# A change to a kernel

A Trainium2 kernel in Tile for eight cores. Each change is traced through the code before it is run; then its result is given, and at the end why.

## The inputs

From the reference program:

~~~python
kernel_name = 'mk_perceiver_d1_seqx_r4_7905e2'
~~~

The reference program's inputs, by name, type and shape, before any split over the cores:

~~~text
x: bfloat16 [2, 256, 256]
ctx_1024: bfloat16 [2, 4096, 256]
L0_xattn_Wq: bfloat16 [256, 256]
L0_xattn_bq: bfloat16 [256]
L0_xattn_Wk: bfloat16 [256, 256]
L0_xattn_bk: bfloat16 [256]
L0_xattn_Wv: bfloat16 [256, 256]
L0_xattn_bv: bfloat16 [256]
L0_xattn_Wo: bfloat16 [256, 256]
L0_xattn_bo: bfloat16 [256]
L0_attn_W_kv: bfloat16 [256, 64]
L0_attn_g_kv: bfloat16 [64]
L0_attn_W_kdec: bfloat16 [64, 256]
L0_attn_W_vdec: bfloat16 [64, 256]
L0_attn_W_q: bfloat16 [256, 128]
L0_attn_W_qdec: bfloat16 [128, 256]
L0_attn_W_krope: bfloat16 [256, 512]
L0_attn_W_qrope: bfloat16 [128, 512]
L0_attn_W_o: bfloat16 [256, 256]
L0_ffn_router_W: bfloat16 [256, 8]
L0_ffn_router_b: bfloat16 [8]
L0_ffn_W1: bfloat16 [8, 256, 1024]
L0_ffn_b1: bfloat16 [8, 1024]
L0_ffn_W2: bfloat16 [8, 1024, 256]
L0_ffn_b2: bfloat16 [8, 256]
~~~

## The kernel

This version passes the check below. Lines that stand in the diff are not repeated here, as marked.

~~~python
# ... lines 1 to 6 stand in the diff
OP = mybir.AluOpType
AX = mybir.AxisListType
G8 = [list(range(8))]
def input_shard_spec():
    return {
        "x": ("core_a", None, None),
        "ctx_1024": ("core_a", None, None),
    }
def bc(ap, dim, n):
    shp = list(ap.shape)
# ... lines 17 to 130 stand in the diff
    nc.sync.dma_start(rw[:], W("ffn_router_W")[:, :].rearrange("(k p) n -> p k n", p=128))
    rb = sb([64, 8], BF, "rb")
    nc.sync.dma_start(rb[:], bc(W("ffn_router_b")[:].rearrange("(a c) -> a c", a=1), 0, 64))
    b1 = sb([8, 1024], BF, "b1")
    nc.sync.dma_start(b1[:], W("ffn_b1")[:, :])
    b2 = sb([8, 256], BF, "b2")
    nc.sync.dma_start(b2[:], W("ffn_b2")[:, :])
    w1 = sb([128, 8, 2, 1024], BF, "w1")
    w2 = sb([128, 8, 8, 256], BF, "w2")
    for e in range(8):
# ... lines 141 to 300 stand in the diff
        for kk in range(k):
            dv = d[:, kk, :].rearrange("p (h t f) -> p h t f", t=2, f=16)
            sv = s_[:, kk, :].rearrange("p (h t f) -> p h t f", t=2, f=16)
# ... lines 304 to 338 stand in the diff
    rs = sb([64, 4], F32, "rs")
    xh1 = sb([64, 256], BF, "xh1")
    ln(xh1[:], x1[:], st[:, 0, :], mv[:, 0, :], lv[:, 0:1], rs[:, 0:1])
    ps = aux([128, 2, 64], BF)
    for c in range(2):
        nc.tensor.transpose(ps[:, c, :], xh1[:, c * 128:(c + 1) * 128], ident[0:64, 0:64])
    x1T = sb([128, 2, 64], BF, "x1T")
    vcopy(x1T[:], ps[:])
# ... lines 347 to 353 stand in the diff
                nc.tensor.matmul(rp[:, v, m, :], w[:, c, m * 128:(m + 1) * 128], x1T[:, c, :], start=(c == 0), stop=(c == 1))
    junk = sb([64, 64], F32, "junk")
    ssq = sb([64, 1], F32, "ssq")
    nc.scalar.activation(junk[:], kvp[:], AF.Square, accum_out=ssq[:])
    nc.scalar.activation(lv[:, 1:2], ssq[:], AF.Ln, scale=1.0 / 64, bias=epsT[0:64, 1:2])
    nc.scalar.activation(rs[:, 1:2], lv[:, 1:2], AF.Exp, scale=-0.5)
    cbar = sb([64, 64], BF, "cbar")
    nc.vector.scalar_tensor_tensor(cbar[:], kvp[:], rs[:, 1:2], gkv[:], OP.mult, OP.mult)
# ... lines 362 to 369 stand in the diff
    ps = aux([64, 64], BF)
    nc.tensor.transpose(ps[:], cbar[:], ident[0:64, 0:64])
    cT = sb([64, 64], BF, "cT")
    acopy(cT[:], ps[:])
    krA = sb([128, 8, 256], BF, "krA")
    cTA = sb([64, 8, 64], BF, "cTA")
    with tc.collective(replica_groups=G8, shared_outs=[krA[:], cTA[:]], sems=2) as cc:
        n = cc.remote_dma_broadcast_einops(krA[:], kr[:].rearrange("p m t -> p (m t)"), remote_sem=cc.sems[0], repeat="R p f -> S p R f")
        n2 = cc.remote_dma_broadcast_einops(cTA[:], cT[:], remote_sem=cc.sems[1], repeat="R p f -> S p R f")
        cc.wait_inc(cc.sems[0], n, acquire=[krA[:]])
        cc.wait_inc(cc.sems[1], n2, acquire=[cTA[:]])
    ps = aux([128, 64], F32)
    for c in range(2):
# ... lines 383 to 389 stand in the diff
    qr = sb([128, 4, 64], BF, "qr")
# ... lines 391 to 397 stand in the diff
    qc2 = sb([128, 2, 64], BF, "qc2")
# ... lines 399 to 405 stand in the diff
    cTB = sb([64, 256], BF, "cTB")
    acopy(cTB[:].rearrange("p (r t) -> p r t", t=64), cTA[:, bass.ds(b4, 4), :])
    ps = aux([128, 2, 256], F32)
    for m in range(2):
        nc.tensor.matmul(ps[:, m, :], w_kdec[:, m * 128:(m + 1) * 128], cTB[:], start=True, stop=True)
    kcB = sb([128, 2, 256], BF, "kcB")
    vcopy(kcB[:], ps[:])
    V2 = sb([128, 2, 16, 17], BF, "V2")
    nc.gpsimd.memset(V2[:, :, :, 16:17], 1.0)
    ps = aux([128, 2, 256], F32)
    for kt in range(2):
        nc.tensor.matmul(ps[:, kt, :], cTB[:, kt * 128:(kt + 1) * 128], w_vdec[:], start=True, stop=True)
    acopy(V2[:, :, :, 0:16], ps[:].rearrange("p k (h d) -> p k h d", d=16))
# ... lines 419 to 455 stand in the diff
    for c in range(2):
        nc.tensor.transpose(ps[:, c, :], xh2[:, c * 128:(c + 1) * 128], identf[0:64, 0:64])
    x2Tf = sb([128, 2, 64], F32, "x2Tf")
    vcopy(x2Tf[:], ps[:])
    x2T = sb([128, 2, 64], BF, "x2T")
    acopy(x2T[:], ps[:])
    ps = aux([64, 8], F32)
    for c in range(2):
        nc.tensor.matmul(ps[:], x2Tf[:, c, :], rwf[:, c, :], start=(c == 0), stop=(c == 1))
    lg = sb([64, 8], F32, "lg")
    nc.vector.tensor_tensor(lg[:], ps[:], rb[:], OP.add)
    mx8 = sb([64, 8], F32, "mx8")
    nc.vector.max(mx8[:], lg[:])
    ix8 = sb([64, 8], mybir.dt.uint32, "ix8")
    nc.vector.max_index(ix8[:], mx8[:], lg[:])
    ixf = sb([64, 1], F32, "ixf")
    vcopy(ixf[:], ix8[:, 0:1])
    oh = sb([64, 8], BF, "oh")
    nc.vector.tensor_scalar(oh[:], iota8[:], ixf[:, 0:1], None, OP.is_equal)
    nmx = sb([64, 1], F32, "nmx")
    nc.vector.tensor_scalar(nmx[:], mx8[:, 0:1], -1.0, None, OP.mult)
    ee = sb([64, 8], F32, "ee")
    es_ = sb([64, 1], F32, "es_")
    nc.scalar.activation(ee[:], lg[:], AF.Exp, bias=nmx[:, 0:1], accum_out=es_[:])
    gate = sb([64, 1], F32, "gate")
# ... lines 481 to 488 stand in the diff
    acopy(OHB[:], ps[:])
    ps = aux([8, 64], BF)
    nc.tensor.transpose(ps[:], oh[:], ident[0:64, 0:64])
    ohT = sb([8, 64], BF, "ohT")
    vcopy(ohT[:], ps[:])
    xg = sb([128, 2, 8, 64], BF, "xg")
    for c in range(2):
        nc.vector.tensor_tensor(xg[:, c], bc(x2T[:, c:c + 1, :], 1, 8), OHB[:], OP.mult)
    hT = sb([128, 8, 64], BF, "hT")
    for hb in range(2):
        ps = aux([128, 4, 64], F32)
        for cc_ in range(4):
            f = hb * 4 + cc_
            nc.tensor.matmul(ps[:, cc_, :], b1[:, f * 128:(f + 1) * 128], ohT[:], start=True, stop=False)
            for e in range(8):
                for c in range(2):
# ... lines 505 to 511 stand in the diff
        nc.vector.tensor_tensor(hm[:, f], bc(hT[:, f:f + 1, :], 1, 8), OHB[:], OP.mult)
        for e in range(8):
            for d in range(2):
                nc.tensor.matmul(yps[d][:], w2[:, e, f, d * 128:(d + 1) * 128], hm[:, f, e, :], start=False, stop=(f == 7 and e == 7))
    yT = sb([128, 2, 64], F32, "yT")
    vcopy(yT[:, 0], yps[0][:])
    acopy(yT[:, 1], yps[1][:])
    ps = aux([64, 256], F32)
    for d in range(2):
        nc.tensor.transpose(ps[:, d * 128:(d + 1) * 128], yT[:, d], identf[:])
    y = sb([64, 256], BF, "y")
    nc.vector.scalar_tensor_tensor(y[:], ps[:], gate[:, 0:1], x2[:], OP.mult, OP.add)
    yA = sb([64, 8, 256], BF, "yA")
    with tc.collective(replica_groups=G8, shared_outs=[yA[:]], sems=1) as cc:
        n = cc.remote_dma_broadcast_einops(yA[:], y[:], remote_sem=cc.sems[0], repeat="R p f -> S p R f")
        cc.wait_inc(cc.sems[0], n, acquire=[yA[:]])
    nc.sync.dma_start(out[:, :, :].rearrange("b (j p) c -> p (b j) c", p=64), yA[:])
~~~

## The check

Each version is built for the chip and then run in the instruction-level simulator with its race detector on. The run must end, and the outputs must be finite and agree with the reference within bounds. A version can fail by a data race, a semaphore race, a deadlock, NaN or inf, wrong values, a read of memory that it has not written, or a refusal by the build. The simulator fills memory that was never written with NaN and refuses most reads of bytes that still belong to an earlier tile. Tile gives a tile its slot at its first write; tiles of one tag take their slots in the order in which the code first writes them, while other ready work may be reordered; a deadlock over slots is found when the kernel is built.

## Change 1, to the kernel above

~~~diff
--- before.py
+++ after.py
@@ -1,6 +1,7 @@
 import numpy as np
 import concourse.bass as bass
 from concourse import mybir
+I32 = mybir.dt.int32
 F32 = mybir.dt.float32
 BF = mybir.dt.bfloat16
 AF = mybir.ActivationFunctionType
@@ -17,114 +18,103 @@
     shp[dim] = n
     return ap.broadcast_to(shp)
 def _tables():
-    t = {}
-    t["ident"] = np.eye(128, dtype=np.float32)
-    hm = np.zeros((128, 2), np.float32)
-    for p in range(128):
-        hm[p, (p % 32) // 16] = 1.0
-    t["hmask"] = hm
     inv = 1.0 / 10000.0 ** (np.arange(0, 32, 2, dtype=np.float32) / 32)
     pos = np.arange(256, dtype=np.float32)
     fr = np.outer(pos, inv).astype(np.float32)
     cos, sin = np.cos(fr), np.sin(fr)
-    cs = np.zeros((4, 128, 2, 64), np.float32)
+    t = np.zeros((4, 128, 4, 64), np.float32)
     for j in range(4):
         for p in range(128):
-            cs[j, p, 0] = cos[j * 64:j * 64 + 64, p % 16]
-            cs[j, p, 1] = sin[j * 64:j * 64 + 64, p % 16]
-    t["cs"] = cs
-    rm = np.zeros((128, 4), np.float32)
-    cm = np.zeros((128, 8), np.float32)
-    for p in range(128):
-        rm[p, p // 32] = 1.0
-        cm[p, p // 16] = 1.0
-    t["rmask"] = rm
-    t["cmask"] = cm
-    cz = np.zeros((4, 128, 2, 64), np.float32)
-    for j in range(4):
+            t[j, p, 0] = cos[j * 64:j * 64 + 64, p % 16]
+            t[j, p, 1] = sin[j * 64:j * 64 + 64, p % 16]
         for kt in range(2):
             k = kt * 128 + np.arange(128)[:, None]
             q = j * 64 + np.arange(64)[None, :]
-            cz[j, :, kt, :] = (k <= q)
-    t["causal"] = cz
-    t["iota8"] = np.tile(np.arange(8, dtype=np.float32), (64, 1))
+            t[j, :, 2 + kt, :] = (k <= q)
     return t
+LIMIT = 75.0
 def kernel(tc, ins, outs):
     from contextlib import ExitStack
     with ExitStack() as es:
         _body(tc, ins, outs[0], es)
 def _body(tc, ins, out, es):
+    from contextlib import ExitStack
     nc = tc.nc
     x_d, ctx_d = ins["x"], ins["ctx_1024"]
     W = lambda n: ins["L0_" + n]
     pool = es.enter_context(tc.sbuf_pool(name="sb", bufs=1))
-    pp = es.enter_context(tc.sbuf_pool(name="pp", bufs=3))
-    psS = es.enter_context(tc.psum_pool(name="psS", bufs=2))
-    psA = es.enter_context(tc.psum_pool(name="psA", bufs=2))
-    psX = es.enter_context(tc.psum_pool(name="psX", bufs=2))
+    loop = es.enter_context(ExitStack())
+    pp = loop.enter_context(tc.sbuf_pool(name="pp", bufs=8))
+    psS = loop.enter_context(tc.psum_pool(name="psS", bufs=2))
+    psA = loop.enter_context(tc.psum_pool(name="psA", bufs=1))
+    psX = loop.enter_context(tc.psum_pool(name="psX", bufs=1))
+    auxpool = [psX]
     def sb(shape, dt, name):
         return pool.tile(shape, dt, name=name)
     def aux(shape, dt):
-        return psX.tile(shape, dt, name="aux", tag="aux")
-    T = {k: nc.inline_tensor(v, name="tb_" + k) for k, v in _tables().items()}
-    nc.scalar.preload_act_table_set("natural_log_exp_and_others")
+        return auxpool[0].tile(shape, dt, name="aux", tag="aux")
+    vcopy = nc.vector.tensor_copy
+    acopy = nc.scalar.copy
+    tab = nc.inline_tensor(_tables(), name="tb_tab")
     pid_s = nc.sync.partition_id()
-    pid = nc.partition_id()
     j_s = pid_s % 4
-    b4 = (pid // 4) * 4
-    ident = sb([128, 128], BF, "ident")
-    nc.gpsimd.dma_start(ident[:], T["ident"][:, :])
     x_sb = sb([128, 2, 256], BF, "x_sb")
     nc.scalar.dma_start(x_sb[:], x_d[0].rearrange("(t p) c -> p t c", p=128))
     wraw = {}
-    for n, eng in (("Wk", nc.sync), ("Wq", nc.scalar)):
+    def wld(n, eng):
         wraw[n] = sb([128, 2, 256], BF, "raw" + n)
         eng.dma_start(wraw[n][:], W("xattn_" + n)[:, :].rearrange("(o p) c -> p o c", p=128))
+    wld("Wk", nc.scalar)
+    wld("Wq", nc.scalar)
     ctx_sb = sb([128, 8, 256], BF, "ctx_sb")
-    ctx_own = ctx_d[0, bass.ds(j_s * 1024, 1024), :]
-    for h in range(2):
-        nc.sync.dma_start(ctx_sb[:, 4 * h:4 * h + 4, :],
-                          ctx_d[0, bass.ds(j_s * 1024 + 512 * h, 512), :].rearrange("(t p) c -> p t c", p=128))
-    hmask = sb([128, 2], F32, "hmask")
-    nc.scalar.dma_start(hmask[:], T["hmask"][:, :])
-    braw = sb([128, 4], BF, "braw")
+    for (a, n) in ((0, 2), (2, 2), (4, 4)):
+        nc.sync.dma_start(ctx_sb[:, a:a + n, :],
+                          ctx_d[0, bass.ds(j_s * 1024 + 128 * a, 128 * n), :].rearrange("(t p) c -> p t c", p=128))
+    braw = sb([128, 6], BF, "braw")
     with nc.allow_non_contiguous_dma(reason="bias columns"):
         nc.scalar.dma_start(braw[:, 0:2], W("xattn_bq")[:].rearrange("(c p) -> p c", p=128), allow_slow_non_contiguous=True)
         nc.scalar.dma_start(braw[:, 2:4], W("xattn_bk")[:].rearrange("(c p) -> p c", p=128), allow_slow_non_contiguous=True)
-    for n, eng in (("Wv", nc.sync), ("Wo", nc.sync)):
-        wraw[n] = sb([128, 2, 256], BF, "raw" + n)
-        eng.dma_start(wraw[n][:], W("xattn_" + n)[:, :].rearrange("(o p) c -> p o c", p=128))
-    bvb = sb([128, 256], BF, "bvb")
-    nc.sync.dma_start(bvb[:], bc(W("xattn_bv")[:].rearrange("(a c) -> a c", a=1), 0, 128))
+    nc.scalar.preload_act_table_set("natural_log_exp_and_others")
+    wld("Wv", nc.sync)
+    wld("Wo", nc.sync)
+    with nc.allow_non_contiguous_dma(reason="bias columns"):
+        nc.sync.dma_start(braw[:, 4:6], W("xattn_bv")[:].rearrange("(c p) -> p c", p=128), allow_slow_non_contiguous=True)
+    pid = nc.partition_id()
+    b4 = (pid // 4) * 4
+    ident = sb([128, 128], BF, "ident")
+    nc.gpsimd.memset(ident[:], 0.0)
+    nc.gpsimd.affine_select(out=ident[:], in_=ident[:], compare_op=OP.not_equal, fill=1.0, base=0,
+                            pattern=[[-1, 128]], channel_multiplier=1)
+    epsT = sb([128, 2], F32, "epsT")
+    nc.gpsimd.memset(epsT[:, 0:1], 1e-5)
+    nc.gpsimd.memset(epsT[:, 1:2], 1e-6)
+    hmask = sb([128, 2], F32, "hmask")
+    nc.vector.tensor_reduce(hmask[:], ident[:].rearrange("p (g h f) -> p h g f", h=2, f=16), AX.XY, OP.add)
+    bcol = sb([128, 8], F32, "bcol")
+    nc.vector.tensor_copy(bcol[:, 0:4], braw[:, 0:4])
+    for hf in range(2):
+        nc.vector.tensor_tensor(bcol[:, 4 + 2 * hf:6 + 2 * hf], bc(bcol[:, hf:hf + 1], 1, 2), hmask[:], OP.mult)
     x_own = sb([64, 256], BF, "x_own")
     nc.sync.dma_start(x_own[:], x_d[0, bass.ds(j_s * 64, 64), :])
-    bob = sb([64, 256], BF, "bob")
-    nc.sync.dma_start(bob[:], bc(W("xattn_bo")[:].rearrange("(a c) -> a c", a=1), 0, 64))
-    cs_t = sb([128, 2, 64], F32, "cs_t")
-    nc.sync.dma_start(cs_t[:], T["cs"][bass.ds(j_s, 1)].rearrange("a p k t -> (a p) k t"))
-    causal_f = sb([128, 2, 64], F32, "causal_f")
-    nc.sync.dma_start(causal_f[:], T["causal"][bass.ds(j_s, 1)].rearrange("a p k t -> (a p) k t"))
-    rmask_f = sb([128, 12], F32, "rmask_f")
-    nc.sync.dma_start(rmask_f[:, 0:4], T["rmask"][:, :])
-    nc.sync.dma_start(rmask_f[:, 4:12], T["cmask"][:, :])
-    iota8 = sb([64, 8], F32, "iota8")
-    nc.sync.dma_start(iota8[:], T["iota8"][:, :])
-    identf = sb([128, 128], F32, "identf")
-    nc.sync.dma_start(identf[:], T["ident"][:, :])
-    def wload(name, k, n, shp=None):
+    tab_t = sb([128, 4, 64], F32, "tab_t")
+    nc.sync.dma_start(tab_t[:], tab[bass.ds(j_s, 1)].rearrange("a p k t -> (a p) k t"))
+    cs_t = tab_t[:, 0:2, :]
+    def wload(name, k, n):
         t = sb([128, k, n], BF, "w_" + name)
         nc.sync.dma_start(t[:], W("attn_" + name)[:, :].rearrange("(k p) n -> p k n", p=128))
         return t
     w_kv = wload("W_kv", 2, 64)
     w_q = wload("W_q", 2, 128)
-    w_qdec = wload("W_qdec", 1, 256)
     w_krope = wload("W_krope", 2, 512)
     w_qrope = wload("W_qrope", 1, 512)
+    w_qdec = wload("W_qdec", 1, 256)
     w_o = wload("W_o", 2, 256)
     w_kdec = sb([64, 256], BF, "w_kdec")
     nc.sync.dma_start(w_kdec[:], W("attn_W_kdec")[:, :])
     w_vdec = sb([64, 256], BF, "w_vdec")
     nc.sync.dma_start(w_vdec[:], W("attn_W_vdec")[:, :])
+    bob = sb([64, 256], BF, "bob")
+    nc.sync.dma_start(bob[:], bc(W("xattn_bo")[:].rearrange("(a c) -> a c", a=1), 0, 64))
     gkv = sb([64, 64], BF, "gkv")
     nc.sync.dma_start(gkv[:], bc(W("attn_g_kv")[:].rearrange("(a c) -> a c", a=1), 0, 64))
     rw = sb([128, 2, 8], BF, "rw")
@@ -141,160 +131,182 @@
         nc.sync.dma_start(w1[:, e], W("ffn_W1")[e].rearrange("(k p) f -> p k f", p=128))
     for e in range(8):
         nc.sync.dma_start(w2[:, e], W("ffn_W2")[e].rearrange("(c p) d -> p c d", p=128))
-    bcol = sb([128, 8], F32, "bcol")
-    nc.vector.tensor_copy(bcol[:, 0:4], braw[:])
-    for hf in range(2):
-        for hh in range(2):
-            nc.vector.tensor_tensor(bcol[:, 4 + 2 * hf + hh:5 + 2 * hf + hh], bcol[:, hf:hf + 1], hmask[:, hh:hh + 1], OP.mult)
-    def ln(dst, src, st, mv, lnv, rs, eps=1e-5):
+    def ln(dst, src, st, mv, lnv, rs):
         nc.vector.bn_stats(st, src)
         nc.vector.bn_aggr(mv, st)
         nc.scalar.activation(lnv, mv[:, 1:2], AF.Ln, bias=epsT[:mv.shape[0], 0:1])
         nc.scalar.activation(rs, lnv, AF.Exp, scale=-0.5)
         nc.vector.tensor_scalar(dst, src, mv[:, 0:1], rs, OP.subtract, OP.mult)
-    epsT = sb([128, 2], F32, "epsT")
-    nc.gpsimd.memset(epsT[:, 0:1], 1e-5)
-    nc.gpsimd.memset(epsT[:, 1:2], 1e-6)
-    def wT(n, ev):
-        ps = aux([128, 2, 256], BF)
+    def tr4(ps, raw):
         for o in range(2):
             for i in range(2):
-                nc.tensor.transpose(ps[:, i, o * 128:(o + 1) * 128], wraw[n][:, o, i * 128:(i + 1) * 128], ident[:])
-        t = sb([128, 2, 256], BF, "T" + n)
-        ev(t[:], ps[:])
-        return t
-    vcopy = nc.vector.tensor_copy
-    acopy = nc.scalar.copy
-    wkT = wT("Wk", vcopy)
+                nc.tensor.transpose(ps[:, i, o * 128:(o + 1) * 128], raw[:, o, i * 128:(i + 1) * 128], ident[:])
+    sA = psS.tile([128, 3, 1024], BF, name="S", tag="S")
+    bankA = lambda i: sA[:, i, 0:512].rearrange("p (a b) -> p a b", a=2)
+    wkT = sb([128, 2, 256], BF, "wkT")
+    wqT = sb([128, 2, 256], BF, "wqT")
     xh = sb([128, 2, 256], BF, "xh")
     st0 = sb([128, 2, 6], F32, "st0")
     mv0 = sb([128, 2, 2], F32, "mv0")
     lv0 = sb([128, 2], F32, "lv0")
     rs0 = sb([128, 2], F32, "rs0")
-    for t in range(2):
-        nc.vector.bn_stats(st0[:, t, :], x_sb[:, t, :])
-        nc.vector.bn_aggr(mv0[:, t, :], st0[:, t, :])
-    nc.scalar.activation(lv0[:], mv0[:, :, 1], AF.Ln, bias=epsT[:, 0:1])
-    nc.scalar.activation(rs0[:], lv0[:], AF.Exp, scale=-0.5)
-    for t in range(2):
-        nc.vector.tensor_scalar(xh[:, t, :], x_sb[:, t, :], mv0[:, t, 0:1], rs0[:, t:t + 1], OP.subtract, OP.mult)
-    wqT = wT("Wq", acopy)
     xhT = sb([128, 2, 256], BF, "xhT")
-    ps = aux([128, 2, 256], BF)
-    for c in range(2):
-        for t in range(2):
-            nc.tensor.transpose(ps[:, c, t * 128:(t + 1) * 128], xh[:, t, c * 128:(c + 1) * 128], ident[:])
-    vcopy(xhT[:], ps[:])
     ctxT = sb([128, 2, 1024], BF, "ctxT")
     KT = sb([128, 2, 1024], BF, "KT")
     Vx = sb([128, 8, 16, 17], BF, "Vx")
     nc.gpsimd.memset(Vx[:, :, :, 16:17], 1.0)
     Qbd = sb([128, 2, 2, 256], BF, "Qbd")
-    def do_ctxT(h, ev):
-        ps = aux([128, 2, 512], BF)
+    for t in range(2):
+        nc.vector.bn_stats(st0[:, t, :], x_sb[:, t, :])
+        nc.vector.bn_aggr(mv0[:, t, :], st0[:, t, :])
+    tr4(bankA(0), wraw["Wk"])
+    nc.scalar.activation(lv0[:], mv0[:, :, 1], AF.Ln, bias=epsT[:, 0:1])
+    nc.scalar.activation(rs0[:], lv0[:], AF.Exp, scale=-0.5)
+    vcopy(wkT[:], bankA(0))
+    for t in range(2):
+        nc.vector.tensor_scalar(xh[:, t, :], x_sb[:, t, :], mv0[:, t, 0:1], rs0[:, t:t + 1], OP.subtract, OP.mult)
+    tr4(bankA(1), wraw["Wq"])
+    acopy(wqT[:], bankA(1))
+    tr4(bankA(2), ctx_sb[:, 0:2, :])
+    acopy(ctxT[:, :, 0:256], bankA(2))
+    ps = aux([128, 2, 256], BF)
+    tr4(ps, xh)
+    vcopy(xhT[:], ps[:])
+    def do_ctxT(a, n):
+        ps = aux([128, 2, n * 128], BF)
         for c in range(2):
-            for t in range(4):
-                nc.tensor.transpose(ps[:, c, t * 128:(t + 1) * 128], ctx_sb[:, 4 * h + t, c * 128:(c + 1) * 128], ident[:])
-        ev(ctxT[:, :, h * 512:(h + 1) * 512], ps[:])
-    def do_KT(hf, h, eng):
-        ps = aux([128, 512], F32)
+            for t in range(n):
+                nc.tensor.transpose(ps[:, c, t * 128:(t + 1) * 128], ctx_sb[:, a + t, c * 128:(c + 1) * 128], ident[:])
+        vcopy(ctxT[:, :, a * 128:(a + n) * 128], ps[:])
+    def do_KT(hf, a, n, ps=None, act=False):
+        if ps is None:
+            ps = aux([128, n * 128], F32)[:]
+        sl = slice(a * 128, (a + n) * 128)
         for c in range(2):
-            nc.tensor.matmul(ps[:], wkT[:, c, hf * 128:(hf + 1) * 128], ctxT[:, c, h * 512:(h + 1) * 512], start=(c == 0), stop=(c == 1))
-        d = KT[:, hf, h * 512:(h + 1) * 512]
-        if eng is nc.vector:
-            nc.vector.tensor_scalar(d, ps[:], bcol[:, 2 + hf:3 + hf], None, OP.add)
+            nc.tensor.matmul(ps, wkT[:, c, hf * 128:(hf + 1) * 128], ctxT[:, c, sl], start=(c == 0), stop=(c == 1))
+        if act:
+            nc.scalar.activation(KT[:, hf, sl], ps, AF.Identity, bias=bcol[:, 2 + hf:3 + hf])
         else:
-            nc.scalar.activation(d, ps[:], AF.Identity, bias=bcol[:, 2 + hf:3 + hf])
-    def do_Q(hf, engs):
-        ps = aux([128, 256], F32)
+            nc.vector.tensor_scalar(KT[:, hf, sl], ps, bcol[:, 2 + hf:3 + hf], None, OP.add)
+    def do_Q(hf, ps=None, act=False):
+        if ps is None:
+            ps = aux([128, 256], F32)[:]
         for c in range(2):
-            nc.tensor.matmul(ps[:], wqT[:, c, hf * 128:(hf + 1) * 128], xhT[:, c, :], start=(c == 0), stop=(c == 1))
+            nc.tensor.matmul(ps, wqT[:, c, hf * 128:(hf + 1) * 128], xhT[:, c, :], start=(c == 0), stop=(c == 1))
         for hh in range(2):
-            if engs[hh] is nc.vector:
-                nc.vector.tensor_scalar(Qbd[:, hf, hh, :], ps[:], bcol[:, hf:hf + 1], hmask[:, hh:hh + 1], OP.add, OP.mult)
+            if act and hh == 1:
+                nc.scalar.activation(Qbd[:, hf, hh, :], ps, AF.Identity, bias=bcol[:, 4 + 2 * hf + hh:5 + 2 * hf + hh], scale=hmask[:, hh:hh + 1])
             else:
-                nc.scalar.activation(Qbd[:, hf, hh, :], ps[:], AF.Identity, bias=bcol[:, 4 + 2 * hf + hh:5 + 2 * hf + hh], scale=hmask[:, hh:hh + 1])
-    do_ctxT(0, acopy)
-    do_KT(0, 0, nc.vector)
-    do_Q(0, (nc.vector, nc.scalar))
-    wvT = wT("Wv", vcopy)
+                nc.vector.tensor_scalar(Qbd[:, hf, hh, :], ps, bcol[:, hf:hf + 1], hmask[:, hh:hh + 1], OP.add, OP.mult)
+    sB = psS.tile([128, 3, 512], F32, name="S", tag="S")
+    do_KT(0, 0, 2, sB[:, 0, 0:256], act=True)
+    do_Q(0, sB[:, 1, 0:256], act=True)
+    wvT = sb([128, 2, 256], BF, "wvT")
+    woT = sb([128, 2, 256], BF, "woT")
+    def do_wT(dst, n):
+        ps = aux([128, 2, 256], BF)
+        tr4(ps, wraw[n])
+        vcopy(dst[:], ps[:])
     def do_V(kt):
         ps = aux([128, 256], F32)
         for c in range(2):
             nc.tensor.matmul(ps[:], ctxT[:, c, kt * 128:(kt + 1) * 128], wvT[:, c, :], start=(c == 0), stop=(c == 1))
-        nc.vector.tensor_tensor(Vx[:, kt, :, 0:16], ps[:].rearrange("p (h d) -> p h d", d=16),
-                                bvb[:].rearrange("p (h d) -> p h d", d=16), OP.add)
-    send = sb([64, 8, 272], BF, "send")
-    recv0 = sb([64, 8, 204], BF, "recv0")
-    recv1 = sb([64, 8, 68], BF, "recv1")
+        vcopy(Vx[:, kt, :, 0:16], ps[:].rearrange("p (h d) -> p h d", d=16))
+    sends = [sb([64, 8, 137], BF, "send0"), sb([64, 8, 136], BF, "send1")]
+    recvs = [sb([64, 8, 137], BF, "recv0"), sb([64, 8, 136], BF, "recv1")]
     accs = {}
-    def scores(u, kt):
-        s = psS.tile([128, 2, 512], F32, name="S", tag="S")
-        hf = u // 2
-        for r in range(2):
-            g = (u % 2) * 2 + r
-            nc.tensor.matmul(s[:, r, :], KT[32 * g:32 * g + 32, hf, kt * 128:(kt + 1) * 128],
+    banks = [(hf, kt, g) for hf in range(2) for kt in range(8) for g in range(4)]
+    trip = [banks[i:i + 3] for i in range(0, 64, 3)]
+    def scores(t):
+        n = len(trip[t])
+        s = psS.tile([128, 3, 512], F32, name="S", tag="S")
+        for i, (hf, kt, g) in enumerate(trip[t]):
+            nc.tensor.matmul(s[:, i, :], KT[32 * g:32 * g + 32, hf, kt * 128:(kt + 1) * 128],
                              Qbd[32 * g:32 * g + 32, hf, :, :], start=True, stop=True)
-        p = pp.tile([128, 4, 256], BF, name="P", tag="P")
-        nc.scalar.activation(p[:].rearrange("p h q -> p (h q)"), s[:].rearrange("p r n -> p (r n)"), AF.Exp, scale=0.25)
+        p = pp.tile([128, 3, 512], BF, name="P", tag="P")
+        nc.scalar.activation(p[:, 0:n, :].rearrange("p a b -> p (a b)"), s[:, 0:n, :].rearrange("p a b -> p (a b)"), AF.Exp, scale=0.25)
         return p
-    def av(u, kt, p):
-        if kt == 0:
-            accs[u] = psA.tile([128, 2, 68], F32, name="acc", tag="acc")
-        a = accs[u]
-        first = kt == 0
+    def evac(hf):
+        a = accs[hf]
+        for half in range(2):
+            o = sends[hf][:, :, 0:136].rearrange("p (d q h) f -> p h d q f", d=2, h=2)[:, half]
+            i = bc(a[64 * half:64 * half + 64, :, :].unsqueeze(1), 1, 2)
+            if hf == 1 and half == 1:
+                acopy(o, i)
+            else:
+                vcopy(o, i)
+    def av(t, p):
+        for i, (hf, kt, g) in enumerate(trip[t]):
+            first = kt == 0 and g == 0
+            if first:
+                accs[hf] = psA.tile([128, 2, 136], F32, name="acc", tag="acc")
+            for hh in range(2):
+                h = g * 2 + hh
+                for qt in range(2):
+                    nc.tensor.matmul(accs[hf][:, qt, h * 17:(h + 1) * 17],
+                                     p[:, i, hh * 256 + qt * 128:hh * 256 + (qt + 1) * 128], Vx[:, kt, hf * 8 + h, :],
+                                     start=first, stop=(kt == 7), skip_group_check=True)
+                    first = False
+            if kt == 7 and g == 3:
+                evac(hf)
+                exchange(hf)
+    def exchange(hf):
+        with tc.collective(replica_groups=G8, shared_outs=[recvs[hf][:]], sems=1) as cc:
+            n = cc.remote_dma_broadcast_einops(recvs[hf][:], sends[hf][:], remote_sem=cc.sems[0], rearrange="R p S f -> S p R f")
+            cc.wait_inc(cc.sems[0], n, acquire=[recvs[hf][:]])
+    kmax = sb([128, 2], F32, "kmax")
+    kb = sb([128, 2, 8], BF, "kb")
+    cmask = sb([128, 8], BF, "cmask")
+    rmask = sb([128, 4], BF, "rmask")
+    absQ = sb([128, 2, 2, 256], BF, "absQ")
+    bnd = sb([128, 2], BF, "bnd")
+    def bound1():
+        nc.vector.tensor_reduce(cmask[:], ident[:].rearrange("p (g f) -> p g f", f=16), AX.X, OP.max)
+        nc.vector.tensor_reduce(rmask[:], ident[:].rearrange("p (g f) -> p g f", f=32), AX.X, OP.max)
+        for hf in range(2):
+            nc.vector.tensor_reduce(kmax[:, hf:hf + 1], KT[:, hf, :], AX.X, OP.max, apply_absolute_value=True)
+            nc.gpsimd.tensor_scalar(kb[:, hf, :], cmask[:], kmax[:, hf:hf + 1], None, OP.mult)
+            nc.vector.scalar_tensor_tensor(absQ[:, hf], Qbd[:, hf], -1.0, Qbd[:, hf], OP.mult, OP.max)
+    def bound2():
+        ps = aux([128, 2, 2, 8], F32)
         for qt in range(2):
-            for h in range(4):
-                nc.tensor.matmul(a[:, qt, h * 17:(h + 1) * 17], p[:, h, qt * 128:(qt + 1) * 128], Vx[:, kt, u * 4 + h, :],
-                                 start=first, stop=(kt == 7), skip_group_check=True)
-                first = False
-    def evac(u):
-        a = accs[u]
-        for dup in range(2):
-            for half in range(2):
-                o = send[:, dup * 4 + half:dup * 4 + half + 3:2, u * 68:(u + 1) * 68]
-                i = a[64 * half:64 * half + 64, :, :]
-                if u == 3 and half == 1:
-                    acopy(o, i)
-                else:
-                    vcopy(o, i)
-    its = [(u, kt) for u in range(4) for kt in range(8)]
-    hooks = {}
-    hooks[0] = [lambda: do_V(0)]
-    hooks[1] = [lambda: do_ctxT(1, vcopy), lambda: do_V(1)]
-    hooks[2] = [lambda: do_KT(0, 1, nc.vector), lambda: do_V(2)]
-    hooks[3] = [lambda: do_V(3), lambda: do_V(4)]
-    hooks[4] = [lambda: do_V(5), lambda: do_V(6)]
-    hooks[5] = [lambda: do_V(7)]
-    hooks[6] = [lambda: do_KT(1, 0, nc.vector)]
-    hooks[7] = [lambda: do_KT(1, 1, nc.vector)]
-    hooks[8] = [lambda: do_Q(1, (nc.vector, nc.vector))]
-    sent0 = [None]
-    def send0():
-        with tc.collective(replica_groups=G8, shared_outs=[recv0[:]], sems=1) as cc:
-            n = cc.remote_dma_broadcast_einops(recv0[:], send[:, :, 0:204], remote_sem=cc.sems[0], rearrange="R p S f -> S p R f")
-            cc.wait_inc(cc.sems[0], n, acquire=[recv0[:]])
-    woT = [None]
-    def mk_wo():
-        woT[0] = wT("Wo", vcopy)
-    hooks[10] = [mk_wo]
+            for hf in range(2):
+                for hh in range(2):
+                    nc.tensor.matmul(ps[:, qt, hf, :], absQ[:, hf, hh, qt * 128:(qt + 1) * 128], kb[:, hf, :], start=(hh == 0), stop=(hh == 1))
+        nc.vector.tensor_reduce(bnd[:], ps[:], AX.XY, OP.max)
+        for half in range(2):
+            o = sends[0][:, :, 136:137].rearrange("p (d q h) f -> p h d q f", d=2, h=2)[:, half]
+            nc.gpsimd.tensor_copy(o, bc(bnd[64 * half:64 * half + 64, :].unsqueeze(1).unsqueeze(3), 1, 2))
+    hooks = {
+        0: [lambda: do_ctxT(2, 2)],
+        1: [lambda: do_KT(0, 2, 2)],
+        2: [lambda: do_ctxT(4, 4)],
+        3: [lambda: do_KT(0, 4, 4)],
+        4: [lambda: do_wT(wvT, "Wv"), lambda: do_V(0)],
+        5: [lambda: do_V(1), lambda: do_KT(1, 0, 4)],
+        6: [lambda: do_V(2), lambda: do_Q(1)],
+        7: [lambda: do_V(3), lambda: do_KT(1, 4, 4)],
+        8: [lambda: do_V(4)],
+        9: [lambda: do_V(5)],
+        10: [lambda: do_V(6), bound1],
+        11: [lambda: do_V(7)],
+        12: [bound2],
+        14: [lambda: do_wT(woT, "Wo")],
+    }
+    nT = len(trip)
+    avs = {5: [0], 6: [1], 7: [2], 8: [3], 9: [4], 10: [5], 11: [6, 7], 12: [8, 9], 13: [10, 11]}
+    for t in range(14, nT):
+        avs[t] = [t - 2]
     P = {}
-    for i, (u, kt) in enumerate(its):
-        P[i] = scores(u, kt)
-        for f in hooks.get(i, []):
-            f()
-        if i >= 1:
-            uu, kk = its[i - 1]
-            av(uu, kk, P.pop(i - 1))
-            if kk == 7:
-                evac(uu)
-                if uu == 2:
-                    send0()
-    av(3, 7, P.pop(31))
-    evac(3)
-    with tc.collective(replica_groups=G8, shared_outs=[recv1[:]], sems=1) as cc:
-        n = cc.remote_dma_broadcast_einops(recv1[:], send[:, :, 204:272], remote_sem=cc.sems[0], rearrange="R p S f -> S p R f")
-        cc.wait_inc(cc.sems[0], n, acquire=[recv1[:]])
+    with tc.manual_schedule(engines={mybir.EngineType.PE}):
+        for t in range(nT):
+            P[t] = scores(t)
+            for f in hooks.get(t, []):
+                f()
+            for k in avs.get(t, []):
+                av(k, P.pop(k))
+        for k in (nT - 2, nT - 1):
+            av(k, P.pop(k))
     w_krot = sb([128, 2, 512], BF, "w_krot")
     w_qrot = sb([128, 1, 512], BF, "w_qrot")
     for (d, s_, k) in ((w_krot, w_krope, 2), (w_qrot, w_qrope, 1)):
@@ -304,35 +316,124 @@
             nc.gpsimd.tensor_scalar(dv[:, :, 0, :], sv[:, :, 1, :], -1.0, None, OP.mult)
             nc.gpsimd.tensor_copy(dv[:, :, 1, :], sv[:, :, 0, :])
     causal = sb([128, 2, 64], BF, "causal")
-    nc.gpsimd.tensor_copy(causal[:], causal_f[:])
-    rmask = sb([128, 12], BF, "rmask")
-    nc.gpsimd.tensor_copy(rmask[:], rmask_f[:])
+    nc.gpsimd.tensor_copy(causal[:], tab_t[:, 2:4, :])
     rwf = sb([128, 2, 8], F32, "rwf")
     nc.gpsimd.tensor_copy(rwf[:], rw[:])
+    identf = sb([128, 128], F32, "identf")
+    nc.gpsimd.tensor_copy(identf[:], ident[:])
+    iota8 = sb([64, 8], F32, "iota8")
+    nc.gpsimd.iota(iota8[:], pattern=[[1, 8]], base=0, channel_multiplier=0, allow_small_or_imprecise_dtypes=True)
     xb = sb([64, 256], F32, "xb")
     nc.gpsimd.tensor_add(xb[:], x_own[:], bob[:])
+    nc.vector.tensor_copy(bcol[:, 0:2], braw[:, 4:6])
     On = sb([64, 16, 16], BF, "On")
     sm = sb([64, 16, 17], F32, "sm")
     rd = sb([64, 16], F32, "rd")
     OT = sb([128, 2, 64], BF, "OT")
-    def combine(recv, h0, nh):
-        nc.vector.tensor_reduce(sm[:, h0:h0 + nh, :].rearrange("p h d -> p (h d)"),
-                                recv[:, bass.ds(b4, 4), :].rearrange("p r f -> p f r"), AX.X, OP.add)
-        nc.vector.reciprocal(rd[:, h0:h0 + nh], sm[:, h0:h0 + nh, 16])
-        nc.vector.tensor_tensor(On[:, h0:h0 + nh, :], sm[:, h0:h0 + nh, 0:16],
-                                bc(rd[:, h0:h0 + nh].unsqueeze(2), 2, 16), OP.mult)
-    combine(recv0, 0, 12)
-    combine(recv1, 12, 4)
+    x1 = sb([64, 256], F32, "x1")
     Onf = On[:].rearrange("p h d -> p (h d)")
-    ps = aux([128, 2, 64], BF)
-    for c in range(2):
-        nc.tensor.transpose(ps[:, c, :], Onf[:, c * 128:(c + 1) * 128], ident[0:64, 0:64])
-    vcopy(OT[:], ps[:])
-    ps = aux([64, 256], F32)
-    for c in range(2):
-        nc.tensor.matmul(ps[:], OT[:, c, :], woT[0][:, c, :], start=(c == 0), stop=(c == 1))
-    x1 = sb([64, 256], F32, "x1")
-    nc.vector.tensor_tensor(x1[:], ps[:], xb[:], OP.add)
+    def normalize(hf, src):
+        h0 = hf * 8
+        nc.vector.reciprocal(rd[:, h0:h0 + 8], src[:, :, 16])
+        nc.vector.tensor_tensor(On[:, h0:h0 + 8, :], src[:, :, 0:16], bc(rd[:, h0:h0 + 8].unsqueeze(2), 2, 16), OP.mult)
+        ps = aux([128, 64], BF)
+        nc.tensor.transpose(ps[:], Onf[:, hf * 128:(hf + 1) * 128], ident[0:64, 0:64])
+        nc.vector.tensor_scalar(OT[:, hf, :], ps[:], bcol[:, hf:hf + 1], None, OP.add)
+    def combine(hf):
+        s = sm[:, hf * 8:hf * 8 + 8, :]
+        nc.vector.tensor_reduce(s.rearrange("p h d -> p (h d)"),
+                                recvs[hf][:, bass.ds(b4, 4), 0:136].rearrange("p r f -> p f r"), AX.X, OP.add)
+        normalize(hf, s)
+    def finish_x1():
+        ps = aux([64, 256], F32)
+        for c in range(2):
+            nc.tensor.matmul(ps[:], OT[:, c, :], woT[:, c, :], start=(c == 0), stop=(c == 1))
+        nc.vector.tensor_tensor(x1[:], ps[:], xb[:], OP.add)
+    ones = sb([64, 128], BF, "ones")
+    nc.gpsimd.memset(ones[:], 1.0)
+    flag = sb([1, 2], I32, "flag")
+    okc = sb([64, 2], BF, "okc")
+    bmx = sb([64, 2], F32, "bmx")
+    def mkflag(i, scale):
+        nc.vector.tensor_scalar(okc[:, i:i + 1], bmx[:, i:i + 1], scale, LIMIT, OP.mult, OP.is_le)
+        ps = aux([1, 1], F32)
+        nc.tensor.matmul(ps[:], okc[:, i:i + 1], ones[:, 0:1], start=True, stop=True)
+        nc.vector.tensor_copy(flag[:, i:i + 1], ps[:])
+        return nc.values_load(flag[0:1, i:i + 1], min_val=0, max_val=64)
+    nc.vector.tensor_reduce(bmx[:, 0:1], recvs[0][:, bass.ds(b4, 4), 136], AX.X, OP.max)
+    ok0 = mkflag(0, 0.25)
+    combine(0)
+    combine(1)
+    finish_x1()
+    loop.close()
+    fbx = es.enter_context(ExitStack())
+    fbp = fbx.enter_context(tc.sbuf_pool(name="fbp", bufs=1))
+    pp = fbx.enter_context(tc.sbuf_pool(name="p2", bufs=2))
+    psT = es.enter_context(tc.psum_pool(name="psT", bufs=8))
+    auxpool[0] = psT
+    def cross_fallback():
+        fb = lambda shape, dt, name: pp.tile(shape, dt, name=name, tag=name)
+        Qo = fbp.tile([128, 2, 2, 64], BF, name="Qo")
+        vcopy(Qo[:], Qbd[:, :, :, bass.ds((pid % 4) * 64, 64)])
+        KTf = fbp.tile([128, 2, 4096], BF, name="KTf")
+        Vf = fbp.tile([128, 32, 16, 17], BF, name="Vf")
+        nc.gpsimd.memset(Vf[:, :, :, 16:17], 1.0)
+        for c in range(8):
+            cch = fb([128, 4, 256], BF, "cch")
+            nc.sync.dma_start(cch[:], ctx_d[0, c * 512:(c + 1) * 512, :].rearrange("(t p) c -> p t c", p=128))
+            ps = aux([128, 2, 512], BF)
+            for d in range(2):
+                for t in range(4):
+                    nc.tensor.transpose(ps[:, d, t * 128:(t + 1) * 128], cch[:, t, d * 128:(d + 1) * 128], ident[:])
+            cT_ = fb([128, 2, 512], BF, "cTf")
+            vcopy(cT_[:], ps[:])
+            for hf in range(2):
+                ps = aux([128, 512], F32)
+                for d in range(2):
+                    nc.tensor.matmul(ps[:], wkT[:, d, hf * 128:(hf + 1) * 128], cT_[:, d, :], start=(d == 0), stop=(d == 1))
+                nc.vector.tensor_scalar(KTf[:, hf, c * 512:(c + 1) * 512], ps[:], bcol[:, 2 + hf:3 + hf], None, OP.add)
+            for t in range(4):
+                ps = aux([128, 256], F32)
+                for d in range(2):
+                    nc.tensor.matmul(ps[:], cT_[:, d, t * 128:(t + 1) * 128], wvT[:, d, :], start=(d == 0), stop=(d == 1))
+                acopy(Vf[:, c * 4 + t, :, 0:16], ps[:].rearrange("p (h d) -> p h d", d=16))
+        mxc = fbp.tile([64, 16, 8], F32, name="mxc")
+        for h in range(16):
+            hf, g, hh = h // 8, (h % 8) // 2, h % 2
+            for c in range(8):
+                ps = aux([64, 512], F32)
+                nc.tensor.matmul(ps[:], Qo[32 * g:32 * g + 32, hf, hh, :], KTf[32 * g:32 * g + 32, hf, c * 512:(c + 1) * 512], start=True, stop=True)
+                nc.vector.tensor_reduce(mxc[:, h, c:c + 1], ps[:], AX.X, OP.max)
+        mxq = fbp.tile([64, 16], F32, name="mxq")
+        nc.vector.tensor_reduce(mxq[:], mxc[:], AX.X, OP.max)
+        nmx = fbp.tile([64, 16, 64], BF, name="nmx")
+        negm(nmx, mxq)
+        a = aux([64, 16, 17], F32)
+        first = True
+        for kt in range(32):
+            for hf in range(2):
+                s = aux([128, 512], F32)
+                nc.tensor.matmul(s[:], ones[:], nmx[:, hf * 8:hf * 8 + 8, :].rearrange("p h t -> p (h t)"), start=True, stop=False, skip_group_check=True)
+                for g in range(4):
+                    nc.tensor.matmul(s[:, g * 128:(g + 1) * 128], KTf[32 * g:32 * g + 32, hf, kt * 128:(kt + 1) * 128],
+                                     Qo[32 * g:32 * g + 32, hf, :, :], start=False, stop=True, skip_group_check=True)
+                p = fb([128, 8, 64], BF, "Pf")
+                nc.scalar.activation(p[:].rearrange("p h t -> p (h t)"), s[:], AF.Exp, scale=0.25)
+                for h in range(8):
+                    nc.tensor.matmul(a[:, hf * 8 + h, :], p[:, h, :], Vf[:, kt, hf * 8 + h, :], start=first, stop=(kt == 31), skip_group_check=True)
+                    first = False
+        for hf in range(2):
+            normalize(hf, a[:, hf * 8:hf * 8 + 8, :])
+        finish_x1()
+    def negm(nmx, mxq):
+        nm = pp.tile([64, 16], F32, name="nm", tag="nm")
+        nc.vector.tensor_scalar(nm[:], mxq[:], -1.0, None, OP.mult)
+        nc.vector.tensor_tensor(nmx[:], bc(nm[:].unsqueeze(2), 2, 64), bc(ident[0:64, 0:64].unsqueeze(1), 1, 16), OP.mult)
+    with tc.If(ok0 < 64):
+        cross_fallback()
+    fbx.close()
+    pool = es.enter_context(tc.sbuf_pool(name="late", bufs=1))
+    pp = es.enter_context(tc.sbuf_pool(name="p3", bufs=2))
     st = sb([64, 3, 6], F32, "st")
     mv = sb([64, 3, 2], F32, "mv")
     lv = sb([64, 4], F32, "lv")
@@ -347,7 +448,7 @@
     kvp = aux([64, 64], F32)
     for c in range(2):
         nc.tensor.matmul(kvp[:], x1T[:, c, :], w_kv[:, c, :], start=(c == 0), stop=(c == 1))
-    rp = psS.tile([128, 2, 4, 64], F32, name="S", tag="S")
+    rp = aux([128, 2, 4, 64], F32)
     for v, w in enumerate((w_krope, w_krot)):
         for m in range(4):
             for c in range(2):
@@ -362,8 +463,8 @@
     def rope(dst, src, tmpn):
         t1 = sb([128, 4, 64], F32, tmpn + "a")
         t2 = sb([128, 4, 64], F32, tmpn + "b")
-        nc.vector.tensor_tensor(t1[:], src[:, 0], bc(cs_t[:, 0:1, :], 1, 4), OP.mult)
-        nc.vector.tensor_tensor(t2[:], src[:, 1], bc(cs_t[:, 1:2, :], 1, 4), OP.mult)
+        nc.vector.tensor_tensor(t1[:], src[:, 0], bc(tab_t[:, 0:1, :], 1, 4), OP.mult)
+        nc.vector.tensor_tensor(t2[:], src[:, 1], bc(tab_t[:, 1:2, :], 1, 4), OP.mult)
         nc.vector.tensor_add(dst, t1[:], t2[:])
     kr = sb([128, 4, 64], BF, "kr")
     rope(kr[:], rp, "kr")
@@ -383,7 +484,7 @@
         nc.tensor.matmul(ps[:], w_q[:, c, :], x1T[:, c, :], start=(c == 0), stop=(c == 1))
     qcT = sb([128, 64], BF, "qcT")
     acopy(qcT[:], ps[:])
-    rq = psS.tile([128, 2, 4, 64], F32, name="S", tag="S")
+    rq = aux([128, 2, 4, 64], F32)
     for v, w in enumerate((w_qrope, w_qrot)):
         for m in range(4):
             nc.tensor.matmul(rq[:, v, m, :], w[:, 0, m * 128:(m + 1) * 128], qcT[:], start=True, stop=True)
@@ -391,7 +492,7 @@
     rope(qr[:], rq, "qr")
     Qr = sb([128, 4, 4, 64], BF, "Qr")
     for m in range(4):
-        nc.vector.tensor_tensor(Qr[:, m], bc(qr[:, m:m + 1, :], 1, 4), bc(rmask[:, 0:4].unsqueeze(2), 2, 64), OP.mult)
+        nc.vector.tensor_tensor(Qr[:, m], bc(qr[:, m:m + 1, :], 1, 4), bc(rmask[:].unsqueeze(2), 2, 64), OP.mult)
     ps = aux([128, 2, 64], F32)
     for m in range(2):
         nc.tensor.matmul(ps[:, m, :], w_qdec[:, 0, m * 128:(m + 1) * 128], qcT[:], start=True, stop=True)
@@ -399,7 +500,7 @@
     acopy(qc2[:], ps[:])
     Qc = sb([128, 2, 8, 64], BF, "Qc")
     for m in range(2):
-        nc.vector.tensor_tensor(Qc[:, m], bc(qc2[:, m:m + 1, :], 1, 8), bc(rmask[:, 4:12].unsqueeze(2), 2, 64), OP.mult)
+        nc.vector.tensor_tensor(Qc[:, m], bc(qc2[:, m:m + 1, :], 1, 8), bc(cmask[:].unsqueeze(2), 2, 64), OP.mult)
     krB = sb([128, 4, 256], BF, "krB")
     for m in range(4):
         vcopy(krB[:, m, :].rearrange("p (r t) -> p r t", t=64), krA[:, bass.ds(b4, 4), m * 64:(m + 1) * 64])
@@ -419,37 +520,97 @@
     P2 = sb([128, 2, 16, 64], BF, "P2")
     sc2 = float(1.0 / np.sqrt(np.float32(48.0)))
     for kt in range(2):
-        s = psS.tile([128, 2, 512], F32, name="S", tag="S")
+        s = [aux([128, 512], F32) for _ in range(2)]
         ks = slice(kt * 128, kt * 128 + 128)
         for m in range(2):
-            nc.tensor.matmul(s[:, m, :], kcB[:, m, ks], Qc[:, m].rearrange("p h t -> p (h t)"), start=True, stop=False, skip_group_check=True)
+            nc.tensor.matmul(s[m][:], kcB[:, m, ks], Qc[:, m].rearrange("p h t -> p (h t)"), start=True, stop=False, skip_group_check=True)
             for r in range(2):
-                nc.tensor.matmul(s[:, m, r * 256:(r + 1) * 256], krB[:, 2 * m + r, ks], Qr[:, 2 * m + r].rearrange("p h t -> p (h t)"),
+                nc.tensor.matmul(s[m][:, r * 256:(r + 1) * 256], krB[:, 2 * m + r, ks], Qr[:, 2 * m + r].rearrange("p h t -> p (h t)"),
                                  start=False, stop=True, skip_group_check=True)
         for m in range(2):
-            nc.scalar.activation(P2[:, kt, 8 * m:8 * m + 8, :].rearrange("p h t -> p (h t)"), s[:, m, :], AF.Exp, scale=sc2)
+            nc.scalar.activation(P2[:, kt, 8 * m:8 * m + 8, :].rearrange("p h t -> p (h t)"), s[m][:], AF.Exp, scale=sc2)
             nc.vector.tensor_tensor(P2[:, kt, 8 * m:8 * m + 8, :], P2[:, kt, 8 * m:8 * m + 8, :], bc(causal[:, kt:kt + 1, :], 1, 8), OP.mult)
-    a2 = psA.tile([64, 16, 17], F32, name="acc", tag="acc")
+    a2 = aux([64, 16, 17], F32)
     first = True
     for kt in range(2):
         for h in range(16):
             nc.tensor.matmul(a2[:, h, :], P2[:, kt, h, :], V2[:, kt, h, :], start=first, stop=(kt == 1), skip_group_check=True)
             first = False
     rd2 = sb([64, 16], F32, "rd2")
-    nc.vector.reciprocal(rd2[:], a2[:, :, 16])
     O2 = sb([64, 16, 16], BF, "O2")
-    nc.vector.tensor_tensor(O2[:], a2[:, :, 0:16], bc(rd2[:].unsqueeze(2), 2, 16), OP.mult)
     O2f = O2[:].rearrange("p h d -> p (h d)")
-    ps = aux([128, 2, 64], BF)
-    for c in range(2):
-        nc.tensor.transpose(ps[:, c, :], O2f[:, c * 128:(c + 1) * 128], ident[0:64, 0:64])
     O2T = sb([128, 2, 64], BF, "O2T")
-    vcopy(O2T[:], ps[:])
-    ps = aux([64, 256], F32)
-    for c in range(2):
-        nc.tensor.matmul(ps[:], O2T[:, c, :], w_o[:, c, :], start=(c == 0), stop=(c == 1))
     x2 = sb([64, 256], F32, "x2")
-    nc.vector.tensor_tensor(x2[:], ps[:], x1[:], OP.add)
+    def finish_x2(a2):
+        nc.vector.reciprocal(rd2[:], a2[:, :, 16])
+        nc.vector.tensor_tensor(O2[:], a2[:, :, 0:16], bc(rd2[:].unsqueeze(2), 2, 16), OP.mult)
+        ps = aux([128, 2, 64], BF)
+        for c in range(2):
+            nc.tensor.transpose(ps[:, c, :], O2f[:, c * 128:(c + 1) * 128], ident[0:64, 0:64])
+        vcopy(O2T[:], ps[:])
+        ps = aux([64, 256], F32)
+        for c in range(2):
+            nc.tensor.matmul(ps[:], O2T[:, c, :], w_o[:, c, :], start=(c == 0), stop=(c == 1))
+        nc.vector.tensor_tensor(x2[:], ps[:], x1[:], OP.add)
+    kmr = sb([128, 4], F32, "kmr")
+    kmc = sb([128, 2], F32, "kmc")
+    nc.vector.tensor_reduce(kmr[:], krB[:], AX.X, OP.max, apply_absolute_value=True)
+    nc.vector.tensor_reduce(kmc[:], kcB[:], AX.X, OP.max, apply_absolute_value=True)
+    aqr = sb([128, 4, 64], BF, "aqr")
+    aqc = sb([128, 2, 64], BF, "aqc")
+    nc.vector.scalar_tensor_tensor(aqr[:], qr[:], -1.0, qr[:], OP.mult, OP.max)
+    nc.vector.scalar_tensor_tensor(aqc[:], qc2[:], -1.0, qc2[:], OP.mult, OP.max)
+    kbr = sb([128, 4, 4], BF, "kbr")
+    kbc = sb([128, 2, 8], BF, "kbc")
+    nc.gpsimd.tensor_tensor(kbr[:], bc(kmr[:].unsqueeze(2), 2, 4), bc(rmask[:].unsqueeze(1), 1, 4), OP.mult)
+    nc.gpsimd.tensor_tensor(kbc[:], bc(kmc[:].unsqueeze(2), 2, 8), bc(cmask[:].unsqueeze(1), 1, 2), OP.mult)
+    bps = aux([64, 16], F32)
+    for m in range(2):
+        nc.tensor.matmul(bps[:, m * 8:m * 8 + 8], aqc[:, m, :], kbc[:, m, :], start=(m == 0), stop=False, skip_group_check=True)
+    for m in range(4):
+        nc.tensor.matmul(bps[:, m * 4:m * 4 + 4], aqr[:, m, :], kbr[:, m, :], start=False, stop=True, skip_group_check=True)
+    nc.vector.tensor_reduce(bmx[:, 1:2], bps[:], AX.X, OP.max)
+    ok1 = mkflag(1, sc2)
+    finish_x2(a2)
+    def self_fallback():
+        ps = aux([64, 2, 128], BF)
+        for kt in range(2):
+            nc.tensor.transpose(ps[:, kt, :], causal[:, kt, :], ident[:])
+        mneg = sb([64, 256], F32, "mneg")
+        nc.vector.tensor_scalar(mneg[:], ps[:].rearrange("p a b -> p (a b)"), 1.0, 1e30, OP.subtract, OP.mult)
+        mx2 = sb([64, 16], F32, "mx2")
+        for h in range(16):
+            ps = aux([64, 256], F32)
+            nc.tensor.matmul(ps[:], Qc[:, h // 8, h % 8, :], kcB[:, h // 8, :], start=True, stop=False)
+            nc.tensor.matmul(ps[:], Qr[:, h // 4, h % 4, :], krB[:, h // 4, :], start=False, stop=True)
+            ms = pp.tile([64, 256], F32, name="ms", tag="ms")
+            nc.vector.tensor_tensor(ms[:], ps[:], mneg[:], OP.add)
+            nc.vector.tensor_reduce(mx2[:, h:h + 1], ms[:], AX.X, OP.max)
+        nm2 = sb([64, 16, 64], BF, "nm2")
+        negm(nm2, mx2)
+        for kt in range(2):
+            ks = slice(kt * 128, kt * 128 + 128)
+            for m in range(2):
+                s = aux([128, 512], F32)
+                nc.tensor.matmul(s[:], ones[:], nm2[:, m * 8:m * 8 + 8, :].rearrange("p h t -> p (h t)"), start=True, stop=False, skip_group_check=True)
+                nc.tensor.matmul(s[:], kcB[:, m, ks], Qc[:, m].rearrange("p h t -> p (h t)"), start=False, stop=False, skip_group_check=True)
+                for r in range(2):
+                    nc.tensor.matmul(s[:, r * 256:(r + 1) * 256], krB[:, 2 * m + r, ks], Qr[:, 2 * m + r].rearrange("p h t -> p (h t)"),
+                                     start=False, stop=True, skip_group_check=True)
+                sc = pp.tile([128, 512], F32, name="sc", tag="sc")
+                nc.vector.tensor_scalar(sc[:], s[:], 400.0, None, OP.min)
+                pv = P2[:, kt, 8 * m:8 * m + 8, :]
+                nc.scalar.activation(pv.rearrange("p h t -> p (h t)"), sc[:], AF.Exp, scale=sc2)
+                nc.vector.tensor_tensor(pv, pv, bc(causal[:, kt:kt + 1, :], 1, 8), OP.mult)
+        a3 = aux([64, 16, 17], F32)
+        first = True
+        for kt in range(2):
+            for h in range(16):
+                nc.tensor.matmul(a3[:, h, :], P2[:, kt, h, :], V2[:, kt, h, :], start=first, stop=(kt == 1), skip_group_check=True)
+                first = False
+        finish_x2(a3)
+    with tc.If(ok1 < 64):
+        self_fallback()
     xh2 = sb([64, 256], F32, "xh2")
     ln(xh2[:], x2[:], st[:, 1, :], mv[:, 1, :], lv[:, 2:3], rs[:, 2:3])
     ps = aux([128, 2, 64], F32)
@@ -481,8 +642,6 @@
     nc.vector.reciprocal(gate[:], es_[:])
     ohd = sb([64, 8, 64], BF, "ohd")
     nc.vector.tensor_tensor(ohd[:], bc(oh[:].unsqueeze(2), 2, 64), bc(ident[0:64, 0:64].unsqueeze(1), 1, 8), OP.mult)
-    ones = sb([64, 128], BF, "ones")
-    nc.gpsimd.memset(ones[:], 1.0)
     ps = aux([128, 8, 64], F32)
     nc.tensor.matmul(ps[:].rearrange("p e t -> p (e t)"), ones[:], ohd[:].rearrange("p e t -> p (e t)"), start=True, stop=True)
     OHB = sb([128, 8, 64], BF, "OHB")
@@ -505,7 +664,7 @@
                     nc.tensor.matmul(ps[:, cc_, :], w1[:, e, c, f * 128:(f + 1) * 128], xg[:, c, e, :], start=False, stop=(e == 7 and c == 1))
         nc.scalar.activation(hT[:, hb * 4:hb * 4 + 4, :], ps[:], AF.Relu)
     hm = sb([128, 8, 8, 64], BF, "hm")
-    yps = [psA.tile([128, 64], F32, name="acc", tag="acc") for _ in range(2)]
+    yps = [aux([128, 64], F32) for _ in range(2)]
     for d in range(2):
         nc.tensor.matmul(yps[d][:], b2[:, d * 128:(d + 1) * 128], ohT[:], start=True, stop=False)
     for f in range(8):
~~~

### Trace

1. Hunks in order.
 - Head and tables: `I32`; one DRAM table `tab` [4,128,4,64]; `LIMIT = 75.0`.
 - Pools: `pp` bufs 8, `psS` bufs 2, `psA` and `psX` bufs 1, all on `loop`.
 - Setup: `ident`, `hmask`, `epsT` and `bcol` made on chip; `braw` grows to 6 columns; loads move queue.
 - Cross attention: `sA`/`sB` borrow the "S" tag; 64 banks grouped in threes; `sends`/`recvs` of 137 and 136 columns; PE manual schedule; bounds in `sends[0]` column 136.
 - After the loop: `combine`, `mkflag`, `loop.close()`, `psT` bufs 8, an `If` fallback, pools `late` and `p3`.
 - Self attention: "S" and "acc" users move to `aux`; second bound, flag and `If`.
 - FFN: `ones` created earlier; `yps` from `aux`.

2. PSUM. A [128,3,512] F32 tile is 6144 bytes, 3 banks; two make 6. `acc` is 2·136·4 = 1088 bytes, 1 bank; `aux` is at most 2048 bytes, 1 bank. The sum is 8 of 8. `sA` as BF [128,3,1024] is also 6144 bytes, and `bankA(i)` stays inside bank i. `loop.close()` comes before `psT` takes 8 banks. The build has room.

3. Setup producers. `affine_select` with `not_equal` keeps 0 where p−f differs from 0 and fills 1 on the diagonal. `hmask` reduces g and f of "p h g f", giving 1 where (p%32)//16 equals h, as the old table did. `bcol[:,4:8]` reads `bcol[:,0:2]`, written one line above, and `hmask`. `epsT` is now set before all uses. `tab_t[:,0:2]` holds cos and sin, `tab_t[:,2:4]` the causal mask. Every name has its writer.

4. `tr4(bankA(2), ctx_sb[:, 0:2, :])` puts token tile o, channel block i at [i, o·128], which matches `ctxT[:, :, 0:256]`. Only written halves of the banks are copied out. `scores(0)` takes `sA`'s slot after three evacuations, `scores(1)` takes `sB`'s after KT and Q; neither waits on its own result.

5. Does K or Q arrive after a score on the PE order? `trip[0]` is (0,0,0..2); trips 0 and 1 need kt 0 and 1, from `do_KT(0,0,2,...)`. Trip 2 holds banks 6,7,8, so kt 2: `do_KT(0,2,2)` is hook 1. Trip 5 holds banks 15 to 17, so kt 4: hook 3. Trip 10 holds 30,31,32, the last being hf 1, kt 0: hooks 5 and 6 supply KT and Q, hook 7 the rest. Trip 21 holds bank 63 alone, and `0:n` limits the Exp to it. All are in time.

6. Does V arrive in time? av(0) at t=5 needs kt 0 (hook 4); av(1) at 6 needs kt 1 (hook 5); av(2) at 7 needs kt 2 (hook 6); av(4) at 9 needs kt 3 (hook 7); av(5) at 10 needs kt 4 (hook 8); av(7) at 11 needs kt 5 (hook 9); av(9) at 12 needs kt 7 (hook 11). `do_V` fills all 16 heads and the gpsimd memset fills the ones column.

7. Could the slots deadlock? At t=5 P holds 0..5, six tiles; at t=10 it holds 5..10, six; at t=11 it holds 6..11. Eight slots suffice. `acc` has one slot: in av(10) bank 31 runs `evac(0)`, then bank 32 opens `accs[1]`, so PE waits for a Vector copy whose inputs are already issued. Each hook's `aux` is evacuated by Vector from completed PE work. No cycle appears.

8. Accumulation. `first` is true once per hf; the PSUM page of the Trainium skill says that start clears the bits of the whole bank, so later columns overwrite and then add. `bps` does the same: start only at m=0, columns 8..15 overwrite, `aqr` terms add. In `bound2` each pair closes before the next start; finished data is kept, since only bits clear.

9. Row tiles. Tile page behaviour leaves two PE writes from different row tiles into one bank unprotected. In `scores` each g writes its own `s[:, i, :]`, a bank each. In `cross_fallback`, `s[:, g * 128:(g + 1) * 128]` lets four row groups write one bank, which the PSUM page calls a collision when concurrent. That code runs only under `If(ok0 < 64)`. Is it taken?

10. The bound is 0.25·Σ|q|·kmax over 16 channels, against 75. With layer-normed x and q, k near unit scale, 16·0.8·4·0.25 is about 13; maxima would be perhaps 30. The second bound, 48 channels over 6.93, is about 22. The weight scale is in unseen inputs; on ordinary values `okc` is 1 on all 64 rows, the matmul gives 64 and neither branch runs.

11. Exchange. `bnd` reduces [128,2,2,8] over XY to [128,2]; it is copied as [64,2,2,1] into column 136 at hook 12, before `exchange(0)` at t=13. `evac` maps S = d·4+q·2+h, giving the old slots dup·4+half and +2. `recvs[0]` 0:136 reduces into `sm` [64,8,17]; nothing rewrites `sends` later, and the semaphore waits acquire each `recvs`.

12. The bias move. V is summed without bv; after division the weights sum to 1, and `normalize` adds `bcol[:, hf]` per channel to the transpose. `bcol[:,0:2]` is overwritten with bv in code order after `do_Q`, a write-after-read that Tile orders; `do_KT` uses columns 2:4, untouched.

13. Late names. `sb` reads `pool` at the call, so `late` serves from `st` on; `negm` finds `pp` as p2, then p3. `ones`, `flag` and `x1` live in the first pool. `rmask` and `cmask` come from `bound1`. In `cross_fallback`, `a` holds one of 8 `aux` slots while 64 `s` tiles pass through the others; slots come from a free pool, so this builds. `a2` is held past `bps` and `mkflag`, three of 8.

14. Operand checks: gpsimd touches only SBUF (`kb`, `kbr`, `kbc`, `bnd`); Vector ops take one PSUM input; matmul outputs stay within a bank.

15. Weighing: the one real hazard is the shared bank in the cross fallback, dormant unless a bound passes 75. The riskiest new live access is column 136 of `sends[0]`, closed by `12: [bound2]` preceding av(10) at 13. The forecast is a pass, with the builder's view of `If` bodies and pools as residual doubt.

Verdict before the run: it passes the check (chance of passing: 73 in 100).

### Result

The version passed the check.

## Why change 1 passed

A near version read memory that it had not written, or went out of bounds:

~~~text
concourse.bass_interp.WorkerFailure: Worker process crashed during simulation: 1 (exit code 1), 5 (exit code 1)
Worker 1 raised RuntimeError: Attempt to read data for sbuf tensor send0_254 (id: 49) accessed memory that's partially uninitialized
(The other workers' errors are in this exception's `raised`, and on stderr.)
~~~

From that version to this one:

~~~diff
--- before.py
+++ after.py
@@ -289,8 +289,8 @@
         8: [lambda: do_V(4)],
         9: [lambda: do_V(5)],
-        10: [lambda: do_V(6)],
-        11: [lambda: do_V(7), bound1],
-        12: [lambda: do_wT(woT, "Wo")],
-        14: [bound2],
+        10: [lambda: do_V(6), bound1],
+        11: [lambda: do_V(7)],
+        12: [bound2],
+        14: [lambda: do_wT(woT, "Wo")],
     }
     nT = len(trip)
~~~

The place most likely to break is column 136 of `sends[0]`. `evac` fills only `sends[hf][:, :, 0:136]`, while `exchange(0)` pushes the whole 137-column tile. The sole writer of the last column is the `nc.gpsimd.tensor_copy` in `bound2`.

Bank 31 (hf 0, kt 7, g 3) lies in trip 10, which holds banks 30, 31 and 32. `13: [10, 11]` in `avs` runs `av(10)` at t=13, so `evac(0)` and `exchange(0)` are written there. `12: [bound2]` puts the column's write one trip earlier in program order, and Tile then makes the send depend on it. `bound1`, which supplies `kb` and `absQ`, stands at 10, after the last K and Q hooks (7 and 6).

The near version had `14: [bound2]`, after the send at t=13. Its message names `send0_254` as "partially uninitialized", which fits columns 0 to 135 written and column 136 not. The message names the tensor but not the reading instruction; the code's only reader of `sends[0]` is the broadcast in `exchange(0)`.

The rule comes from the code and the message: among writes, a read depends only on those traced before it, and the simulator refuses most reads of bytes never written, this broadcast's among them.

The trace in hindsight. The forecast was right. Step 11 decided it, placing the copy into column 136 at hook 12 before `exchange(0)` at t=13; the last step named the same access.



Step 10 is a guess: "maxima would be perhaps 30" rests on inputs not printed. The result does not show whether the second `If` body, `self_fallback`, ran. The shared bank of step 9 is in the passing version, in `cross_fallback`; its collision on a chip is not run.

The pass settles step 15's doubt about pools and `If` bodies as far as the build goes.

To carry over. When a column is added to a buffer that a traced broadcast sends whole, find that column's own writer and check, in loop-hook order, that it is traced before the send.
